# A change to a kernel

A Trainium2 kernel in raw Bass. Each change is traced through the code before it is run; then its result is given, and at the end why.

## The inputs

From the reference program:

~~~python
kernel_name = 'mk_vit_tower_d1_tok_img768_r4_33a39f'
~~~

The reference program's inputs, by name, type and shape:

~~~text
x: float32 [64, 224, 224, 3]
L0_tok_W: float32 [768, 192]
L0_tok_b: float32 [192]
L0_tok_class_token: float32 [192]
L0_tok_pos_emb: float32 [197, 192]
L0_attn_Wqkv: float32 [192, 576]
L0_attn_bqkv: float32 [576]
L0_attn_Wout: float32 [192, 192]
L0_attn_bout: float32 [192]
L0_ffn_gate_weight: float32 [16, 192]
L0_ffn_Wg: float32 [16, 768, 192]
L0_ffn_Wu: float32 [16, 768, 192]
L0_ffn_Wd: float32 [16, 192, 768]
L0_ffn_Ws_g: float32 [384, 192]
L0_ffn_Ws_u: float32 [384, 192]
L0_ffn_Ws_d: float32 [192, 384]
~~~

## The kernel

This version passes the check below. Parts that the changes do not touch are left out, as marked.

~~~python
from contextlib import ExitStack
import concourse.bass as bass
from concourse import mybir
ALU = mybir.AluOpType
ACT = mybir.ActivationFunctionType
AX = mybir.AxisListType
F32 = mybir.dt.float32
F32R = mybir.dt.float32r
BF16 = mybir.dt.bfloat16
F16 = mybir.dt.float16
I32 = mybir.dt.int32
P = 128
# ... lines 13 to 15 left out
TOK = GRID * GRID + 1
T1 = TOK - P
TILES = ((0, P), (P, T1))
D = 192
KH = D // 2
DPATCH = PATCH * PATCH * 3
KC = DPATCH // P
HEADS = 12
HH = HEADS // 2
# ... lines 25 to 27 left out
DH = D // HEADS
VW = KH + HH
EPS = 1e-5
N = IMAGES * TOK
E = 16
CAP = (N * 2 + E - 1) // E
NBLK = (N + P - 1) // P
NPAD = NBLK * P
CHUNKS = 8
F_EXP = 4 * D
FT = F_EXP // P
F_SH = F_EXP // 2
FS = F_SH // P
# ... lines 41 to 44 left out
assert CAP * CHUNKS == N and CAP == 4 * ST_N
def wait(eng, sem, value):
    if isinstance(value, int) and value <= 0:
        return
    eng.wait_ge(sem, value)
class SharedWeights:
    def __init__(self, nc, ctx):
        def sb(name, shape, dt=F32):
            return ctx.enter_context(nc.sbuf_tensor(name, shape, dt))
        self.raw = sb("w_raw", [P, 2, XT, F_SH])
        self.gu = sb("w_gu", [P, 2, WT, F_SH], F32R)
        self.d_raw = sb("wd_raw", [P, FS, D])
        self.d = sb("w_d", [P, FS, 2, D], F32R)
# ... lines 58 to 61 left out
def stage_a(nc, dram, ws):
    ctx = ExitStack()
    with ctx:
        def sb(name, shape, dt=F32):
            return ctx.enter_context(nc.sbuf_tensor(name, shape, dt))
        def sem(name):
            return ctx.enter_context(nc.semaphore(name))
# ... lines 69 to 75 left out
        bout = sb("bout", [P, D])
# ... lines 77 to 81 left out
        sel_sum = sb("sel_sum", [VW, KH])
        minus_half = sb("minus_half", [P, 2])
        of_head = sb("of_head", [KH, HH])
# ... lines 85 to 101 left out
        vz = [sb(f"vz{u}", [P, 2, HEADS, VW]) for u in range(2)]
# ... lines 103 to 106 left out
        o_raw = [sb(f"o_raw{u}", [VW, 2, TOK]) for u in range(2)]
        rec = sb("rec", [VW, 2, TOK])
# ... lines 109 to 114 left out
        tab = [sb(f"tab{u}", [P, 2, ROW]) for u in range(2)]
        x2T = [sb(f"x2T{u}", [KH, 2, TOK]) for u in range(2)]
        ex = sb("ex", [E, TOK])
        ex1 = sb("ex1", [E, TOK])
        sT = [sb(f"sT{u}", [E, TOK]) for u in range(2)]
        ps_max = [ctx.enter_context(nc.psum_tensor(f"ps_max{i}", [P, 512], F32)) for i in range(3)]
        ps_st = [ctx.enter_context(nc.psum_tensor(f"ps_st{i}", [P, 512], F32)) for i in range(2)]
# ... lines 122 to 127 stand in the diff
        const_dve = sem("const_dve")
        pad_out = sem("pad_out")
        cls_ld = sem("cls_ld")
        passed = sem("passed")
        pat_ld = [sem(f"pat_ld{u}") for u in range(2)]
        tok_ps = sem("tok_ps")
        h_ready = sem("h_ready")
# ... lines 135 to 144 left out
        kl_ready = sem("kl_ready")
# ... lines 146 to 158 left out
        st_ps = sem("st_ps")
        exp_done = sem("exp_done")
        sel_done = sem("sel_done")
        pv_ps = sem("pv_ps")
        pv_used = sem("pv_used")
# ... lines 164 to 174 left out
        x2T_ready = sem("x2T_ready")
# ... lines 176 to 190 left out
        UN = 9
# ... lines 192 to 205 left out
        def wait_apart(eng, s, value):
            wait(eng, s, value)
            if not isinstance(value, int):
# ... lines 209 to 211 left out
        def _(sp):
            for u in range(2):
                sp.dma_start(patches[u][:], dram["patches"][u]).then_inc(pat_ld[u], 16)
            for dst, src in ((w_tok[:], dram["tok_W"].rearrange("(c p) n -> p c n", p=P)),
# ... lines 216 to 218 left out
                             (bv[:], dram["bqkv"][None, 2 * D:3 * D].to_broadcast([P, D])),
                             (bout[:], dram["bout"][None, :].to_broadcast([P, D])),
                             (pos[:, 0, :], dram["pos"][0:P, :]),
                             (pos[0:T1, 1, :], dram["pos"][P:TOK, :]),
                             (tokb[:, 0, :], dram["tok_b"][None, :].to_broadcast([P, D])),
                             (tokb[:, 1, :], dram["tok_b"][None, :].to_broadcast([P, D]))):
# ... lines 225 to 234 left out
            def slot(s, u, a, b, c):
                v = 1 - u
                if b and not (isinstance(s, int) and s + 2 >= IMAGES):
# ... lines 238 to 243 left out
                base = (s - 1) * TOK
                if c:
                    wait_apart(sp, h2_ready, s)
                    sp.dma_start(dram["h2"][bass.ds(base, P), :], h2[v][:, 0, :]).then_inc(h2_out[v], 16)
                    sp.dma_start(dram["h2"][bass.ds(base + P, T1), :], h2[v][0:T1, 1, :]).then_inc(h2_out[v], 16)
                if a:
                    wait_apart(sp, st_ps, UN * s)
# ... lines 251 to 257 left out
                    wait_apart(sp, kl_ready, s + 2)
# ... lines 259 to 263 left out
                if c:
                    wait_apart(sp, x2T_ready, s)
                    sp.dma_start(dram["x2T"].rearrange("(k p) n -> p k n", p=KH)[:, :, bass.ds(base, TOK)], x2T[v][:])\
# ... lines 267 to 270 left out
                if c:
                    wait_apart(sp, sT_ready, s)
                    sp.dma_start(dram["sT"][:, bass.ds(base, TOK)], sT[v][:]).then_inc(sT_out[v], 16)
                    wait_apart(sp, tab_x, s)
                    wait_apart(sp, sc_ready, s)
                    sp.dma_start(dram["tab"][bass.ds(base, P), :], tab[v][:, 0, :]).then_inc(tab_out[v], 16)
                    sp.dma_start(dram["tab"][bass.ds(base + P, T1), :], tab[v][0:T1, 1, :]).then_inc(tab_out[v], 16)
# ... lines 278 to 285 left out
        def _(pool):
            made = [0]
            def made_one(ins):
                made[0] += 1
                ins.then_inc(const_pool, 1)
                pool.wait_ge(const_pool, made[0])
            for t, val in ((ident, 0.0), (minus_half, -0.5), (mv1, 0.0), (of_head, 1.0)):
                made_one(pool.memset(t[:], val))
            made_one(pool.affine_select(out=ident[:], in_=ident[:], compare_op=ALU.not_equal, fill=1.0, base=0,
                                        pattern=[[-1, P]], channel_multiplier=1))
            made_one(pool.affine_select(out=of_head[:], in_=of_head[:], compare_op=ALU.is_ge, fill=0.0, base=0,
                                        pattern=[[-DH, HH]], channel_multiplier=1))
            made_one(pool.affine_select(out=of_head[:], in_=of_head[:], compare_op=ALU.is_ge, fill=0.0,
                                        base=DH - 1, pattern=[[DH, HH]], channel_multiplier=-1))
            assert made[0] == CONST_EARLY
            for t, val in ((sel_sum, 0.0), (mask0, 0.0), (pad_scores, -1.0), (mv2, 0.0), (rec, 0.0),
                           (vz[0], 0.0), (vz[1], 0.0)):
                made_one(pool.memset(t[:], val))
            for u in range(2):
                made_one(pool.memset(q_rows[u][:].bitcast(F32), 0.0))
                made_one(pool.memset(k_rows[u][:].bitcast(F32), 1.0))
            made_one(pool.affine_select(out=sel_sum[:].rearrange("p (j d) -> p j d", j=HH),
                                        in_=sel_sum[:].rearrange("p (j d) -> p j d", j=HH),
                                        compare_op=ALU.not_equal, fill=1.0, base=-KH,
                                        pattern=[[-1, HH], [0, DH]], channel_multiplier=1))
            made_one(pool.affine_select(out=mask0[:], in_=mask0[:], compare_op=ALU.is_ge, fill=BIG, base=0,
                                        pattern=[[0, 2], [-1, P]], channel_multiplier=1))
            for u in range(2):
                ones = vz[u][:, :, :, KH:VW].rearrange("p t (a j) c -> p (t a) j c", a=2)
                made_one(pool.affine_select(out=ones, in_=ones, compare_op=ALU.not_equal, fill=1.0, base=0,
                                            pattern=[[0, 4], [1, HH], [-1, HH]], channel_multiplier=0))
            made_one(pool.tensor_copy(ident_bf[:], ident[:]))
            assert made[0] == CONST_POOL, made[0]
            pool.wait_ge(const_ld, 16 * CONST_LOADS)
            def slot(s, u, a, b, c):
                v = 1 - u
                if a:
                    wait(pool, var1_s, s + 2)
                    pool.tensor_tensor(rstd1[:], var1[:], minus_half[:], ALU.pow).then_inc(rstd1_s, 1)
# ... lines 325 to 331 stand in the diff
                if c:
                    wait(pool, var2_s, s)
                    pool.tensor_tensor(rstd2[:], var2[:], minus_half[:], ALU.pow).then_inc(rstd2_s, 1)
                if b:
                    for unit in range(UN):
                        g, part = divmod(unit, 3)
                        wait_apart(pool, exp_done, UN * s + unit + 1)
                        if part < 2:
                            hd = 4 * g + 2 * part
                            x = pt0[u][:, hd:hd + 2, 0:P]
# ... lines 342 to 345 left out
                        pool.affine_select(out=x, in_=x, compare_op=ALU.is_ge, fill=0.0, base=0,
                                           pattern=[[0, n], [1, w]], channel_multiplier=-1).then_inc(sel_done, 1)
# ... lines 348 to 352 left out
        def _(act):
            act.wait_ge(const_ld, 16 * CONST_LOADS)
            def slot(s, u, a, b, c):
                v = 1 - u
                def exps(g):
                    if g == 0:
                        wait(act, pv_ps, 2 * (s - 1))
                    for part in range(3):
                        unit = 3 * g + part
                        bank = st_banks[part]
                        wait(act, st_ps, UN * s + unit + 1)
                        if part < 2:
                            hd = 4 * g + 2 * part
                            act.activation(pt0[u][:, hd:hd + 2, :],
                                           bank[:, 0:2 * TP].rearrange("p (j t) -> p j t", j=2)[:, :, 0:TOK], ACT.Exp,
                                           scale=DH ** -0.5).then_inc(exp_done, 1)
                        else:
                            act.activation(pt1[u][0:T1, 4 * g:4 * g + 4, :],
                                           bank[0:T1, :].rearrange("p (j t) -> p j t", j=4)[:, :, P - 1 - T1:P - 1],
                                           ACT.Exp, scale=DH ** -0.5).then_inc(exp_done, 1)
                if a:
                    wait(act, xnT_ps, s + 2)
                    wait(act, v_ps, s)
                    act.activation(xnT[v][:], ps7[0:KH, 0:ST_N].rearrange("p (a t) -> p a t", a=2), ACT.Copy)\
                        .then_inc(xnT_ready, 1)
                if b:
                    wait(act, mT_ps, s + 1)
                    if not isinstance(s, int) or s >= 2:
                        wait(act, mrow_ld[u], (s - u) * 8)
                    act.activation(mT[u][:], ps_max[0][0:HEADS, 0:TOK], ACT.Copy, scale=-1.0).then_inc(mT_ready, 1)
                if a:
                    wait(act, q_ps, s + 2)
                    if not isinstance(s, int) or s >= 1:
# ... lines 386 to 391 left out
                    for half in range(2):
                        last = act.activation(k_h[v][:, half, :], ps7[0:KH, half * TOK:(half + 1) * TOK],
# ... lines 394 to 398 left out
                if c:
                    wait(act, x2T_ps, s)
                    if not isinstance(s, int) or s >= 3:
                        wait(act, x2T_out[v], (s - 1 - v) * 8)
                    act.activation(x2T[v][:], ps7[0:KH, 0:ST_N].rearrange("p (a t) -> p a t", a=2), ACT.Copy)\
                        .then_inc(x2T_ready, 1)
                if a:
                    if isinstance(s, int) and s == -1:
                        act.wait_ge(const_pool, CONST_POOL)
                    wait(act, k_ready, s + 2)
                    for j in range(PP):
                        last = act.activation(k_rows[v][0:32, :, j, 0:TOK], k_h[v][32 * j:32 * (j + 1)].bitcast(F32),
                                              ACT.Copy)
                    last.then_inc(krows_ready, 1)
                if b:
                    exps(2)
                def raw(half):
# ... lines 416 to 422 stand in the diff
                if c:
                    wait(act, lg_ps, s)
                    wait(act, ex1_s, s - 1)
                    act.activation(ex[:], ps5[0:E, 0:TOK], ACT.Exp, scale=-1.0).then_inc(lg_used, 1)
                if b:
                    raw(1)
                if c:
                    wait(act, sT_ps, s)
                    if not isinstance(s, int) or s >= 3:
                        wait(act, tab_out[v], (s - 1 - v) * 16)
                    for t, (_, n) in enumerate(TILES):
                        last = act.activation(tab[v][0:n, t, SC0:ROW], ps6[0:n, t * E:(t + 1) * E], ACT.Copy)
                    last.then_inc(sc_ready, 1)
            def split_weights():
                act.wait_ge(ws.loaded, 48)
                act.activation(ws.gu[:, :, 0:XT, :], ws.raw[:], ACT.Copy).then_inc(ws.high, 1)
                act.activation(ws.d[:, :, 0, :], ws.d_raw[:], ACT.Copy).then_inc(ws.high, 1)
            slots(act, slot, split_weights)
        @block.vector
        def _(dve):
# ... lines 443 to 463 left out
            def slot(s, u, a, b, c):
                v = 1 - u
                def reciprocals(half, i, w):
                    wait(dve, pv_used, 2 * i + half + 1)
                    if half == 0:
                        wait(dve, bc_ps, i)
                    last = vec.reciprocal(rec[KH:VW, half, :], o_raw[w][KH:VW, half, :])
                    if half == 1:
                        last.then_inc(rec_ready, 1)
                def maxima(lo, hi):
                    for m in range(lo, hi):
# ... lines 475 to 479 left out
                        vec.tensor_reduce(mx[0:n, t, 2 * pair:2 * pair + 2],
                                          ps_max[m % 3][0:n, 0:2 * TP].rearrange("p (j t) -> p j t", j=2)[:, :, 0:keys],
# ... lines 482 to 497 left out
                if c:
                    wait(dve, bc_ps, s)
                    wait(dve, wo_ps, s - 2)
                    vec.tensor_tensor(oT[v][:], o_raw[v][0:KH, :, :],
# ... lines 502 to 520 left out
                if c:
                    wait(dve, wo_ps, s)
                    if not isinstance(s, int) or s >= 3:
# ... lines 524 to 543 left out
                if c:
                    wait(dve, rstd2_s, s)
                    if not isinstance(s, int) or s >= 3:
# ... lines 547 to 551 left out
                if a:
                    low_part(k_l, k_h, ps7, bk, k_ready, kl_ready)
                    if isinstance(s, int) and s == -1:
                        dve.wait_ge(const_pool, CONST_POOL)
                    wait(dve, st_ps, UN * s)
# ... lines 557 to 564 left out
                    for t, (_, n) in enumerate(TILES):
                        for half in range(2):
                            dst = vz[v][0:n, t, half * HH:(half + 1) * HH, :].rearrange("p j c -> p (j c)")
                            dst = bass.AP(tensor=dst.tensor, offset=dst.offset,
                                          ap=[list(dst.ap[0]), [VW + DH, HH], [1, DH]])
                            col = t * D + half * KH
                            last = vec.tensor_tensor(dst, ps5[0:n, col:col + KH].rearrange("p (j d) -> p j d", j=HH),
                                                    bv[0:n, half * KH:(half + 1) * KH]
                                                    .rearrange("p (j d) -> p j d", j=HH), ALU.add)
                    last.then_inc(v_ready, 1)
                if c:
# ... lines 576 to 582 left out
                    if not isinstance(s, int) or s >= 3:
# ... lines 584 to 594 left out
        def _(pe):
# ... lines 596 to 604 left out
            def slot(s, u, a, b, c):
                v = 1 - u
                def embed(lo, hi):
                    for i in range(lo, hi):
                        t, k = divmod(i, KC)
                        t0, n = TILES[t]
                        if i == 0:
                            wait(pe, pat_ld[v], (s + 1 - v) * 8 + 16)
                            if isinstance(s, int) and s <= 1:
# ... lines 614 to 616 left out
                        last = mm(ps5[0:n, t * D:(t + 1) * D], patches[v][:, k, t0:t0 + n], w_tok[:, k, :],
                                  start=k == 0, stop=k == KC - 1)
                    if hi == 2 * KC:
                        last.then_inc(tok_ps, 1)
                def masked(m):
                    pair, t = divmod(m, 2)
                    half, j = divmod(pair, PP)
# ... lines 624 to 629 stand in the diff
                    mm(bank[0:n, 0:2 * TP].rearrange("p (j t) -> p j t", j=2)[:, :, t0:t0 + n], ident_bf[0:n, 0:n],
                       mask0[0:n, :, 0:n], start=False, stop=True).then_inc(mx_ps, 1)
                def sums():
                    wait(pe, rec_ready, s)
                    if isinstance(s, int) and s == 1:
                        wait(pe, ql_ready, s + 1)
                    else:
# ... lines 637 to 652 left out
                if isinstance(s, int) and s == 0:
# ... lines 654 to 657 left out
                for m in range(MX):
                    if b:
                        masked(m)
                    if a and m < 6:
                        embed(EMBED[m], EMBED[m + 1])
                    if c and m == 6:
                        sums()
                    if c and m in (8, 10):
# ... lines 666 to 675 stand in the diff
                    for t, (t0, n) in enumerate(TILES):
                        last = nc.tensor.transpose(ps_max[0][0:HEADS, t0:t0 + n], mx[0:n, t, :], ident[0:n, 0:n])
                    last.then_inc(mT_ps, 1)
                def project(which, bank, done):
                    for half in range(2):
                        for k in range(2):
                            col = which * D + half * KH
                            last = mm(bank[0:KH, half * TOK:(half + 1) * TOK], w_qkv[:, k, col:col + KH],
                                      xnT[v][:, k, :], start=k == 0, stop=k == 1)
                    last.then_inc(done, 1)
                def scores(g):
                    if g == 0:
                        wait(pe, mrow_ld[u], (s - u) * 8 + 16)
                        wait(pe, pv_used, 2 * s)
                    for part in range(3):
                        unit = 3 * g + part
                        bank = st_banks[part]
                        wait(pe, exp_done, UN * s + unit - 2)
                        if part < 2:
                            half, j = divmod(2 * g + part, PP)
                            last = mm(bank[:, 0:2 * TP], k_rows[u][:, half, j, 0:P], q_rows[u][:, half, j, :, :],
                                      start=True, stop=True)
                        else:
                            for i in range(2):
                                half, j = divmod(2 * g + i, PP)
                                last = mm(bank[0:T1, i * 2 * P:(i + 1) * 2 * P], k_rows[u][:, half, j, P:TOK],
                                          q_rows[u][:, half, j, :, TP - P:TP], start=i == 0, stop=i == 1)
                        last.then_inc(st_ps, 1)
                if a:
# ... lines 705 to 710 left out
                    project(1, ps7, k_ps)
# ... lines 712 to 720 left out
                            last = mm(ps5[0:n, t * D:(t + 1) * D], xnT[v][:, k, t0:t0 + n], w_qkv[:, k, 2 * D:3 * D],
                                      start=k == 0, stop=k == 1)
                    last.then_inc(v_ps, 1)
                if b:
                    scores(1)
                if c:
                    wait(pe, xn2_ready, s)
# ... lines 728 to 752 stand in the diff
                    if a:
                        wait(pe, v_ready, s + 2)
                    else:
                        wait(pe, h2_ready, s)
                    for k in range(2):
                        last = mm(ps5[0:E, 0:TOK], w_gate[:, k, :], x2T[v][:, k, :], start=k == 0, stop=k == 1)
                    last.then_inc(lg_ps, 1)
# ... lines 760 to 772 left out
CH = ST_N
SH_CHUNKS = N // CH
STEPS = 32
GT = (CAP + P - 1) // P
LAST = CAP - (GT - 1) * P
IDX_GROUPS = ((0, 3), (3, 6), (6, 9), (9, 12), (12, GT))
assert SH_CHUNKS == 2 * E and STEPS == 4 * (SH_CHUNKS // 4)
# ... lines 780 to 785 left out
def stage_s(nc, dram, idx_all, ws):
    ctx = ExitStack()
    with ctx:
        def sb(name, shape, dt=F32):
            return ctx.enter_context(nc.sbuf_tensor(name, shape, dt))
        def sem(name):
            return ctx.enter_context(nc.semaphore(name))
# ... lines 793 to 798 left out
        hidh = [sb(f"hidh{u}", [P, FS, CH], F32R) for u in range(2)]
        hidl = [sb(f"hidl{u}", [P, FS, CH], F32R) for u in range(2)]
        os_ = [sb(f"os{u}", [P, 4, D]) for u in range(2)]
        s1 = sb("s1", [P, CAP])
        hits = sb("hits", [P, CAP], BF16)
# ... lines 804 to 813 left out
        keep_run = sb("keep_run", [NBLK, E * P])
# ... lines 815 to 817 left out
        before = sb("before", [NBLK, 2 * E])
# ... lines 819 to 821 left out
        earlier = sb("earlier", [NBLK, NBLK])
        ones = sb("ones", [NBLK, NBLK])
        rank = sb("rank", [NBLK, E, P + 1], F16)
        slot_no = sb("slot_no", [NBLK, CAP], F16)
        ge = sb("ge", [NBLK, CAP], F16)
        onehot = sb("onehot", [NBLK, CAP], F16)
        jcol = sb("jcol", [P, GT])
# ... lines 829 to 833 left out
        ps_d = [ctx.enter_context(nc.psum_tensor(f"ps_d{i}", [P, 512], F32)) for i in range(2)]
        ps_i = [ctx.enter_context(nc.psum_tensor(f"ps_i{i}", [P, 512], F32)) for i in range(2)]
        wld = sem("wld")
        s_ld = sem("s_ld")
        cst = sem("cst")
# ... lines 839 to 847 left out
        hl_ready = sem("hl_ready")
# ... lines 849 to 860 left out
        thr_ld = sem("thr_ld")
        rk = sem("rk")
        rk_ps = sem("rk_ps")
        oh_ge = sem("oh_ge")
        oh_s = sem("oh_s")
        ix_ps = sem("ix_ps")
        ix_used = sem("ix_used")
# ... lines 868 to 873 stand in the diff
            if not isinstance(value, int):
                eng.sem_inc(passed, 1)
        def chunks(eng, chunk, middle):
            half = SH_CHUNKS // 2
            for lo_c, hi_c, second in ((0, half, False), (half, SH_CHUNKS, True)):
                start = lo_c
                if not second:
                    for c in range(2):
                        chunk(c, c % 2, False)
                    start = lo_c + 2
                stop = hi_c - 2 if second else hi_c
                with eng.Fori(0, (stop - start) // 2) as it:
                    for u in range(2):
                        chunk(it * 2 + (start + u), (start + u) % 2, second)
                if second:
                    for c in range(hi_c - 2, hi_c):
                        chunk(c, c % 2, True)
                else:
                    middle()
        block = ctx.enter_context(nc.Block())
        @block.sync
        def _(sp):
# ... lines 896 to 912 left out
            def chunk(c, u, second):
                more = not (isinstance(c, int) and c + 1 >= SH_CHUNKS)
                if not (isinstance(c, int) and c + 2 >= SH_CHUNKS):
                    wait_apart(sp, xl_ready, c + 1)
                    load_x(c + 2, u)
                if not (isinstance(c, int) and c == 0):
# ... lines 919 to 928 left out
            def middle():
                sp.wait_ge(thr_s, STEPS)
                sp.dma_start(dram["thr"], thr[0:P:CHUNKS, :].bitcast(F32)).then_inc(thr_st, 16)
                sp.wait_ge(thr_st, 16)
                sp.dma_start(thr_b[:], dram["thr"].rearrange("e one -> one e").to_broadcast([NBLK, E]))\
                    .then_inc(thr_ld, 16)
            chunks(sp, chunk, middle)
            for i in range(2):
                store(SH_CHUNKS - 1, 1, i)
            for u in range(2):
                sp.wait_ge(os_out[u], 64 * SH_CHUNKS // 2)
        @block.gpsimd
        def _(pool):
            made = [0]
            def made_one(ins):
                made[0] += 1
                ins.then_inc(cst, 1)
                pool.wait_ge(cst, made[0])
            made_one(pool.memset(same_expert[:], 1.0))
            v = same_expert[:].rearrange("p (e c) -> p e c", e=E)
            made_one(pool.affine_select(out=v, in_=v, compare_op=ALU.is_ge, fill=0.0, base=0,
                                        pattern=[[-CHUNKS, E], [0, CHUNKS]], channel_multiplier=1))
            made_one(pool.affine_select(out=v, in_=v, compare_op=ALU.is_ge, fill=0.0, base=CHUNKS - 1,
                                        pattern=[[CHUNKS, E], [0, CHUNKS]], channel_multiplier=-1))
            made_one(pool.memset(ones[:], 1.0))
# ... lines 954 to 971 stand in the diff
                    pool.wait_ge(xl_ready, 1)
                elif not isinstance(c, int) or c > 1:
                    wait(pool, hl_ready, FS * (c - 1))
                pool.tensor_tensor(xs[u][W64:P, 1, :], xr[u][W64:P, 1, :], xs[u][W64:P, 1, :].bitcast(F32),
                                   ALU.subtract).then_inc(x1_ready, 1)
                wait(pool, x1_ready, c + 1)
                pool.tensor_tensor(xs[u][:, 2, :], xr[u][:, 2, :], xs[u][:, 2, :].bitcast(F32), ALU.subtract)\
                    .then_inc(xl_ready, 1)
            def low(c, u, f):
                wait(pool, hh_ready, FS * c + f + 1)
                pool.tensor_tensor(hidl[u][:, f, :], prod[(u + f) % 2][:], hidh[u][:, f, :].bitcast(F32),
                                   ALU.subtract).then_inc(hl_ready, 1)
            split_x(0, 0)
            def chunk(c, u, second):
                if not (isinstance(c, int) and c + 1 >= SH_CHUNKS):
# ... lines 987 to 993 stand in the diff
                wait(act, xs_ld[u], (c - u) * 32 + 64)
                wait(act, g_ps, FS * (c - 1))
                act.activation(xs[u][:], xr[u][:], ACT.Copy).then_inc(xh_ready, 1)
            def silu(c, u, f):
                wait(act, g_ps, FS * c + f + 1)
                wait(act, prod_ready, FS * c + f - 1)
                act.activation(sg[(u + f) % 2][:], ps_g[(u + f) % 2][:, 0:CH], ACT.Silu).then_inc(sg_ready, 1)
            def high(c, u, f):
                wait(act, prod_ready, FS * c + f + 1)
                if f == 0:
                    wait(act, dn_ps, 4 * (c - 1))
                act.activation(hidh[u][:, f, :], prod[(u + f) % 2][:], ACT.Copy).then_inc(hh_ready, 1)
            high_x(0, 0)
            def chunk(c, u, second):
                if not (isinstance(c, int) and c + 1 >= SH_CHUNKS):
# ... lines 1009 to 1015 left out
            chunks(act, chunk, lambda: None)
        @block.vector
        def _(dve):
            vec = nc.vector
            vec.memset(thr[:], 0).then_inc(thr_init, 1)
            vec.memset(bitf[:], float(1 << 30)).then_inc(thr_init, 1)
            dve.wait_ge(thr_init, 2)
# ... lines 1023 to 1029 stand in the diff
                vec.tensor_tensor(cand[:], thr[:], biti[:], ALU.bitwise_or).then_inc(cand_s, 1)
                wait(dve, cand_s, k + 1)
                vec.tensor_scalar(hits[:], s1[:], cand[:].bitcast(F32), None, ALU.is_ge, ALU.add,
                                  accum_out=cnt[:]).then_inc(cnt_s, 1)
            def settle(k):
                wait(dve, cnt_ps, k + 1)
                vec.tensor_scalar(inc[:], ps_i[0][:, 0:1], CAP - 0.5, bitf[:], ALU.is_ge, ALU.mult)\
                    .then_inc(inc_s, 1)
# ... lines 1038 to 1043 left out
            def product(c, u, f):
                wait(dve, sg_ready, FS * c + f + 1)
                wait(dve, hl_ready, FS * c + f - 1)
                vec.tensor_tensor(prod[(u + f) % 2][:], sg[(u + f) % 2][:], ps_u[(u + f) % 2][:, 0:CH], ALU.mult)\
                    .then_inc(prod_ready, 1)
            def outputs(c, u, i):
                for t in range(2 * i, 2 * i + 2):
                    n = TILES[t % 2][1]
                    wait(dve, dn_ps, 4 * c + t + 1)
                    if t == 0:
                        wait(dve, hs_ld[u], (c - u) * 32 + 64)
                        if not isinstance(c, int) or c >= 2:
# ... lines 1056 to 1058 left out
            def make_list(j):
                wait(dve, ix_ps, NG * j)
                wait(dve, list_s, j)
                vec.tensor_scalar(ge[:], slot_no[:], lo[:, bass.ds(j, 1)], None, ALU.is_ge).then_inc(oh_ge, 1)
                wait(dve, oh_ge, j + 1)
                vec.scalar_tensor_tensor(onehot[:], slot_no[:], hi[:, bass.ds(j, 1)], ge[:], ALU.is_lt, ALU.mult)\
                    .then_inc(oh_s, 1)
            def take(j, u, g):
                t0, t1 = IDX_GROUPS[g]
                wait(dve, ix_ps, NG * j + g + 1)
                bank = ps_i[(u + g) % 2]
                for t in range(t0, t1):
                    n, c0 = rows_of(t), (t - t0) * (P + 1)
                    vec.tensor_scalar(junk[0:n, t, :], bank[0:n, c0:c0 + P], jcol[0:n, t:t + 1], None, ALU.is_le,
                                      ALU.add, accum_out=bcol[0:n, t:t + 1])
                n = rows_of(t1 - 1)
                vec.tensor_copy(acol[0:n, t0:t1],
                                bank[0:n, 0:(t1 - t0) * (P + 1)].rearrange("p (t b) -> p t b", b=P + 1)[:, :, P])\
                    .then_inc(ix_used, 1)
            def write_list(j):
                wait(dve, ix_used, NG * (j + 1) + 1)
                vec.scalar_tensor_tensor(idx_all[:, bass.ds(j * GT, GT)], acol[:], float(P), bcol[:], ALU.mult,
                                         ALU.add).then_inc(list_s, 1)
            def chunk(c, u, second):
                has_out = not (isinstance(c, int) and c == 0)
# ... lines 1084 to 1108 left out
                        outputs(c - 1, 1 - u, 1)
                    settle(2 * c + 1)
                    halve(2 * c + 1)
            def middle():
                n = [0]
                def step(ins):
                    n[0] += 1
                    ins.then_inc(rk, 1)
# ... lines 1117 to 1122 stand in the diff
                for run, op, o in ((g_run, ALU.is_gt, 0), (e_run, ALU.is_equal, E)):
                    step(vec.tensor_tensor(m3, s2[:], per_block, op))
                    step(vec.tensor_tensor_scan(run[:], keep_run[:], mask[:], 0.0, ALU.mult, ALU.add))
                    step(vec.tensor_copy(tots[:, o:o + E], run[:].rearrange("p (e b) -> p e b", e=E)[:, :, P - 1]))
                dve.wait_ge(rk_ps, 1)
                step(vec.tensor_copy(before[:], ps_i[1][0:NBLK, 0:2 * E]))
                step(vec.tensor_scalar(need[:], ps_i[1][0:NBLK, 2 * E:3 * E], -1.0, float(CAP), ALU.mult, ALU.add))
                step(vec.tensor_tensor(lo[:], before[:, E:2 * E], need[:], ALU.min))
                step(vec.tensor_tensor(lo[:], lo[:], before[:, 0:E], ALU.add))
                g3 = g_run[:].rearrange("p (e b) -> p e b", e=E)
                e3 = e_run[:].rearrange("p (e b) -> p e b", e=E)
                step(vec.tensor_tensor(g3, g3, before[:, 0:E, None].to_broadcast([NBLK, E, P]), ALU.add))
                step(vec.tensor_tensor(e3, e3, before[:, E:2 * E, None].to_broadcast([NBLK, E, P]), ALU.add))
                step(vec.tensor_tensor(e3, e3, need[:, :, None].to_broadcast([NBLK, E, P]), ALU.min))
                step(vec.tensor_tensor(rank[:, :, 0:P], g3, e3, ALU.add))
                step(vec.tensor_copy(hi[:], rank[:, :, P - 1]))
                step(vec.memset(bcol[:], 0.0))
                vec.memset(acol[:], 0.0).then_inc(ix_used, 1)
                dve.wait_ge(ix_used, 1)
            chunks(dve, chunk, middle)
            for i in range(2):
                outputs(SH_CHUNKS - 1, 1, i)
        @block.tensor
        def _(pe):
# ... lines 1147 to 1153 stand in the diff
                wait(pe, prod_ready, FS * c + f - 1)
                for m, bank in ((0, ps_g), (1, ps_u)):
                    for wt, xt in PASSES:
                        last = mm(bank[(u + f) % 2][:, 0:CH], w_gu[:, m, wt, f * P:(f + 1) * P], xs[u][:, xt, :],
                                  start=wt == 0, stop=wt == WT - 1)
                last.then_inc(g_ps, 1)
            def down(c, u, i):
                for t in range(2 * i, 2 * i + 2):
                    t0, n = TILES[t % 2]
                    cols = slice(i * TOK + t0, i * TOK + t0 + n)
                    wait(pe, hl_ready, FS * c + FS)
                    wait(pe, os_ready, 4 * c + t - 1)
                    for k in range(FS):
                        for i_, (hid, part) in enumerate(((hidh, 0), (hidh, 1), (hidl, 0))):
                            last = mm(ps_d[t % 2][0:n, 0:D], hid[u][:, k, cols], w_d[:, k, part, :],
                                      start=k == 0 and i_ == 0, stop=k == FS - 1 and i_ == 2)
# ... lines 1170 to 1173 left out
            def lists(j, u, g):
# ... lines 1175 to 1178 left out
                for t in range(t0, t1):
                    n, c0 = rows_of(t), (t - t0) * (P + 1)
                    last = mm(ps_i[(u + g) % 2][0:n, c0:c0 + P + 1], onehot[:, t * P:t * P + n],
                              rank[:, bass.ds(j, 1), :].rearrange("p e b -> p (e b)"), start=True, stop=True)
                last.then_inc(ix_ps, 1)
            def chunk(c, u, second):
                has_out = not (isinstance(c, int) and c == 0)
# ... lines 1186 to 1205 left out
            def middle():
                pe.wait_ge(rk, 6)
                mm(ps_i[1][0:NBLK, 0:2 * E], earlier[:], tots[:], start=True, stop=True)
                mm(ps_i[1][0:NBLK, 2 * E:4 * E], ones[:], tots[:], start=True, stop=True).then_inc(rk_ps, 1)
                pe.wait_ge(rk, 16)
            chunks(pe, chunk, middle)
            for i in range(2):
                down(SH_CHUNKS - 1, 1, i)
def stage_e(nc, dram, idx_all):
    ctx = ExitStack()
    with ctx:
        def sb(name, shape, dt=F32):
            return ctx.enter_context(nc.sbuf_tensor(name, shape, dt))
        def sem(name):
            return ctx.enter_context(nc.semaphore(name))
        CT = 3
        CHN = GT // CT
        FIRST = [c * CT * P for c in range(CHN)] + [CAP]
        CMAX = CAP - FIRST[CHN - 1]
# ... lines 1225 to 1231 left out
        xT = [sb(f"xT{u}", [P, XT, CAP], F32R) for u in range(2)]
# ... lines 1233 to 1244 left out
        ps_d = [ctx.enter_context(nc.psum_tensor(f"eps_d{i}", [P, 512], F32)) for i in range(2)]
        ps_t = [ctx.enter_context(nc.psum_tensor(f"eps_t{i}", [P, 512], F32)) for i in range(2)]
        cst = sem("e_cst")
# ... lines 1248 to 1265 left out
        hl_ready = sem("ehl_ready")
# ... lines 1267 to 1270 left out
        def wait_apart(eng, s, value):
            wait(eng, s, value)
            if not isinstance(value, int):
                eng.sem_inc(passed, 1)
        def order():
# ... lines 1276 to 1291 left out
            assert turn == GT and nxt == GT
# ... lines 1293 to 1296 left out
        def is_first(e, c, f):
            return isinstance(e, int) and e == 0 and c == 0 and f == 0
# ... lines 1299 to 1327 left out
        def _(pool):
            made = [0]
            def made_one(ins):
                made[0] += 1
                ins.then_inc(cst, 1)
                pool.wait_ge(cst, made[0])
            made_one(pool.memset(ident[:], 0.0))
            made_one(pool.affine_select(out=ident[:], in_=ident[:], compare_op=ALU.not_equal, fill=1.0, base=0,
                                        pattern=[[-1, P]], channel_multiplier=1))
            made_one(pool.memset(xg[0][:, GT - 1, :], 0.0))
            made_one(pool.memset(xg[1][:, GT - 1, :], 0.0))
# ... lines 1339 to 1348 left out
            def scatter(e, u, t):
                if t == 0:
                    wait(pool, idxs_ready, e + 1)
                    if not isinstance(e, int) or e >= 1:
# ... lines 1353 to 1371 left out
            def expert(e, u, more, more2):
                last_down = None
                for kind, c, t in order():
                    if kind == "gu" and c == 0 and not (isinstance(e, int) and e == 0) and t == 0:
# ... lines 1376 to 1383 left out
                    elif kind == "dn" and not (isinstance(e, int) and e == 0):
                        last_down = (e - 1, 1 - u, t)
                    elif kind == "ga" and more2:
                        gather(e + 2, u, t)
                    elif kind == "wd" and more:
# ... lines 1389 to 1395 left out
        def _(act):
            def high_x(e, u, t):
                wait(act, tr_ps, GT * e + t + 1)
                n = rows_of(t)
                act.activation(xT[u][:, :, t * P:t * P + n],
                               ps_t[(u + t) % 2][:, 0:XT * P].rearrange("p (k t) -> p k t", k=XT)[:, :, 0:n],
                               ACT.Copy).then_inc(xh_ready, 1)
            def high_d(e, u):
                wait(act, d_ld, 16 * (e + 1))
                wait(act, dn_ps, GT * (e - 1))
                act.activation(w_d[u][:, :, 0, :], wd_raw[:], ACT.Copy).then_inc(dh_ready, 1)
            def high(back, e, c, f):
                n = UNITS * (e - back) + FT * c + f
                wait(act, prod_ready, n + 1)
                act.activation(hidh[c % 2][:, f, 0:size(c)], prod[f % 2][:, 0:size(c)], ACT.Copy)\
                    .then_inc(hh_ready, 1)
            def low_y(e, u, t):
# ... lines 1413 to 1417 left out
                act.activation(y_low[(u + t) % 2][0:n, :], ps_d[(u + t) % 2][0:n, D:2 * D], ACT.Copy,
# ... lines 1419 to 1422 left out
            def expert(e, u, more, more2):
                for kind, c, t in order():
# ... lines 1425 to 1433 left out
                    elif kind == "dn" and c == 0:
                        low_y(e, u, t)
                    elif kind == "dn" and not (isinstance(e, int) and e == 0):
                        low_y(e - 1, 1 - u, t)
                    elif kind == "tr" and more:
                        high_x(e + 1, 1 - u, t)
                    elif kind == "wd" and more:
# ... lines 1441 to 1446 left out
        def _(dve):
            vec = nc.vector
            def copy_g(e, u):
                if not isinstance(e, int) or e >= 2:
                    wait_apart(dve, gathered[u], (e - u) * (16 * GT // 2))
                vec.tensor_copy(idx_g[u][:], idx_all[:, bass.ds(e * GT, GT)]).then_inc(idxg_ready, 1)
# ... lines 1453 to 1470 left out
            def product(e, c, f):
                wait(dve, sg_ready, UNITS * e + FT * c + f + 1)
                wait(dve, hl_ready, UNITS * e + FT * c + f - 1)
                vec.tensor_tensor(prod[f % 2][:, 0:size(c)], sg[f % 2][:, 0:size(c)], ps_u[f % 2][:, 0:size(c)],
                                  ALU.mult).then_inc(prod_ready, 1)
            def low(back, e, c, f):
                wait(dve, hh_ready, UNITS * (e - back) + FT * c + f + 1)
                vec.tensor_tensor(hidl[c % 2][:, f, 0:size(c)], prod[f % 2][:, 0:size(c)],
                                  hidh[c % 2][:, f, 0:size(c)].bitcast(F32), ALU.subtract).then_inc(hl_ready, 1)
            def scaled(e, u, t):
                n = rows_of(t)
                if t == 0:
                    wait(dve, score_ready, e + 1)
                    if not isinstance(e, int) or e >= 1:
# ... lines 1485 to 1496 left out
            dve.wait_ge(cst, 4)
# ... lines 1498 to 1500 left out
            def expert(e, u, more, more2):
                for kind, c, t in order():
                    if kind == "gu":
                        n = UNITS * e + FT * c + t
                        if c == 0 and t == 0 and not (isinstance(e, int) and e == 0):
# ... lines 1506 to 1512 left out
                        if (c, t) == (0, 4):
                            if more2:
                                copy_g(e + 2, u)
                            if not isinstance(e, int) or e >= 2:
                                wait_apart(dve, scattered[u], (e - u) * (16 * GT // 2))
                            vec.tensor_copy(idx_s[u][:], idx_all[:, bass.ds(e * GT, GT)]).then_inc(idxs_ready, 1)
                    elif kind == "dn" and c == 0:
                        scaled(e, u, t)
                    elif kind == "dn" and not (isinstance(e, int) and e == 0):
                        scaled(e - 1, 1 - u, t)
                    elif kind == "tr" and more:
# ... lines 1524 to 1531 left out
        def _(pe):
            mm = nc.tensor.matmul
            pe.wait_ge(cst, 4)
# ... lines 1535 to 1543 left out
            def down(e, u, t):
                c = min(t // CT, CHN - 1)
                wait(pe, hl_ready, UNITS * e + FT * (c + 1))
# ... lines 1547 to 1551 left out
                bank = ps_d[(u + t) % 2]
                for k in range(FT):
                    mm(bank[0:n, 0:2 * D], hidh[c % 2][:, k, cols], w_d[u][:, k].rearrange("p h n -> p (h n)"),
                       start=k == 0, stop=False)
                    last = mm(bank[0:n, 0:D], hidl[c % 2][:, k, cols], w_d[u][:, k, 0, :],
# ... lines 1557 to 1560 left out
            def expert(e, u, more, more2):
                for kind, c, t in order():
                    if kind == "gu":
# ... lines 1564 to 1569 left out
                        for m, bank in ((0, ps_g), (1, ps_u)):
                            for wt, xt in PASSES:
                                last = mm(bank[t % 2][:, 0:size(c)], w_gu[:, m, wt, t * P:(t + 1) * P],
                                          xT[u][:, xt, FIRST[c]:FIRST[c + 1]], start=wt == 0, stop=wt == WT - 1)
                        last.then_inc(gu_ps, 1)
                    elif kind == "dn" and c == 0:
                        down(e, u, t)
                    elif kind == "dn" and not (isinstance(e, int) and e == 0):
                        down(e - 1, 1 - u, t)
                    elif kind == "tr" and more:
# ... lines 1580 to 1584 left out
def program(nc, dram):
    with nc.sbuf_tensor("idx_all", [P, E * GT], I32) as idx_all:
        with ExitStack() as ctx:
            ws = SharedWeights(nc, ctx)
            stage_a(nc, dram, ws)
            stage_s(nc, dram, idx_all, ws)
        stage_e(nc, dram, idx_all)
def layouts(i):
# ... lines 1593 to 1600 left out
    return {
# ... lines 1602 to 1604 left out
        "Wout": a["L0_attn_Wout"], "bout": a["L0_attn_bout"], "gateT": a["L0_ffn_gate_weight"].T,
# ... lines 1606 to 1608 left out
        "WsdT": a["L0_ffn_Ws_d"].reshape(D, FS, P).transpose(2, 1, 0),
# ... lines 1610 to 1625 left out
~~~

## The check

Each version is built for the chip and then run in the instruction-level simulator with its race detector on. The run must end, and the outputs must be finite and agree with the reference within bounds. A version can fail by a data race, a semaphore race, a deadlock, NaN or inf, wrong values, a read of memory that it has not written, or a refusal by the build. The simulator fills memory that was never written with NaN and refuses most reads of bytes that still belong to an earlier tile.

## Change 1, to the kernel above

~~~diff
--- before.py
+++ after.py
@@ -122,6 +122,7 @@
         ps5 = ctx.enter_context(nc.psum_tensor("ps5", [P, 512], F32))
         ps6 = ctx.enter_context(nc.psum_tensor("ps6", [P, 512], F32))
         ps7 = ctx.enter_context(nc.psum_tensor("ps7", [P, 512], F32))
+        pv_banks = (ps_max[1], ps_st[0])
         st_banks = (ps_st[0], ps_st[1], ps_max[2])
         const_ld = sem("const_ld")
         const_pool = sem("const_pool")
@@ -325,7 +326,6 @@
                 if b:
                     wait(pool, h_ready, s + 1)
                     wait(pool, h2_ready, s - 1)
-                    bo = bout[:, None, :].to_broadcast([P, 2, D])
                     pool.tensor_tensor(h_res[u][:, 0, :], h[u][:, 0, :], bout[:], ALU.add)
                     pool.tensor_tensor(h_res[u][0:T1, 1, :], h[u][0:T1, 1, :], bout[0:T1, :], ALU.add)\
                         .then_inc(hres_ready, 1)
@@ -416,7 +416,7 @@
                     wait(act, pv_ps, 2 * s + half + 1)
                     if half == 0:
                         wait(act, oT_ready, s - 1)
-                    act.activation(o_raw[u][:, half, :], (ps7, ps_st[0])[half][0:VW, 0:TOK], ACT.Copy)\
+                    act.activation(o_raw[u][:, half, :], pv_banks[half][0:VW, 0:TOK], ACT.Copy)\
                         .then_inc(pv_used, 1)
                 if b:
                     raw(0)
@@ -624,6 +624,8 @@
                     t0, n = TILES[t]
                     bank = ps_max[m % 3]
                     wait(pe, mx_red, MX * s + m - 2)
+                    if m == 1:
+                        wait(pe, pv_used, 2 * s - 1)
                     for head in range(2):
                         mm(bank[0:n, head * TP:(head + 1) * TP], q_rows[u][0:KH, half, j, head, t0:t0 + n],
                            k_rows[u][0:KH, half, j, :], start=head == 0, stop=False)
@@ -666,10 +668,10 @@
                         out_projection((m - 8) // 2)
                 if a:
                     wait(pe, xn_ready, s + 2)
-                    if c:
-                        wait(pe, pv_used, 2 * s - 1)
+                    if isinstance(s, int) and s < 2:
+                        wait(pe, kl_ready, s + 1)
                     else:
-                        wait(pe, kl_ready, s + 1)
+                        wait(pe, x2T_ready, s - 1)
                     transposes(ps7, xn, TILES).then_inc(xnT_ps, 1)
                 if b:
                     wait(pe, mx_red, MX * (s + 1))
@@ -728,25 +730,24 @@
                     if a:
                         wait(pe, kl_ready, s + 2)
                     else:
-                        wait(pe, pv_used, 2 * s - 1)
+                        wait(pe, x2T_ready, s - 1)
                     transposes(ps7, tab[v], TILES).then_inc(x2T_ps, 1)
                 if b:
                     scores(2)
                 def weighted(half):
-                    wait(pe, sel_done, UN * s + (6 if half == 0 else UN))
-                    bank = (ps7, ps_st[0])[half]
+                    bank = pv_banks[half]
                     for j in range(HH):
                         hd = half * HH + j
+                        if hd == HH:
+                            wait(pe, sel_done, UN * s + 7)
+                        elif hd % 4 == 0:
+                            wait(pe, sel_done, UN * s + 3 * (hd // 4 + 1))
                         mm(bank[0:VW, 0:TOK], vz[u][:, 0, hd, :], pt0[u][:, hd, :], start=j == 0, stop=False)
                         last = mm(bank[0:VW, P:TOK], vz[u][0:T1, 1, hd, :], pt1[u][0:T1, hd, :],
                                   start=False, stop=j == HH - 1)
                     last.then_inc(pv_ps, 1)
                 if b:
                     wait(pe, v_ready, s + 1)
-                    if c:
-                        wait(pe, x2T_ready, s)
-                    else:
-                        wait(pe, kl_ready, s + 2)
                     weighted(0)
                 if c:
                     wait(pe, x2T_ready, s)
@@ -868,6 +869,7 @@
         list_s = sem("list_s")
         passed = sem("passed_s")
         CST = 12
+        CST_EARLY = 6
         NG = len(IDX_GROUPS)
         def wait_apart(eng, s, value):
             wait(eng, s, value)
@@ -954,18 +956,7 @@
             made_one(pool.memset(earlier[:], 1.0))
             made_one(pool.affine_select(out=earlier[:], in_=earlier[:], compare_op=ALU.is_gt, fill=0.0, base=0,
                                         pattern=[[1, NBLK]], channel_multiplier=-1))
-            made_one(pool.memset(keep_run[:], 1.0))
-            k = keep_run[:].rearrange("p (e b) -> p e b", e=E)
-            made_one(pool.affine_select(out=k, in_=k, compare_op=ALU.not_equal, fill=0.0, base=0,
-                                        pattern=[[0, E], [1, P]], channel_multiplier=0))
-            made_one(pool.iota(rank[:, :, P:P + 1], pattern=[[0, E], [0, 1]], base=0, channel_multiplier=1,
-                               allow_small_or_imprecise_dtypes=True))
-            made_one(pool.iota(slot_no[:], pattern=[[1, CAP]], base=0, channel_multiplier=0,
-                               allow_small_or_imprecise_dtypes=True))
-            made_one(pool.iota(jcol[:], pattern=[[P, GT]], base=0, channel_multiplier=1,
-                               allow_small_or_imprecise_dtypes=True))
-            made_one(pool.memset(idx_all[:], 0))
-            assert made[0] == CST
+            assert made[0] == CST_EARLY
             def split_x(c, u):
                 wait(pool, xh_ready, c + 1)
                 if isinstance(c, int) and c == 1:
@@ -987,7 +978,21 @@
                     split_x(c + 1, 1 - u)
                 for f in range(FS):
                     low(c, u, f)
-            chunks(pool, chunk, lambda: None)
+            def middle():
+                wait(pool, hl_ready, FS * SH_CHUNKS // 2)
+                made_one(pool.memset(keep_run[:], 1.0))
+                k = keep_run[:].rearrange("p (e b) -> p e b", e=E)
+                made_one(pool.affine_select(out=k, in_=k, compare_op=ALU.not_equal, fill=0.0, base=0,
+                                            pattern=[[0, E], [1, P]], channel_multiplier=0))
+                made_one(pool.iota(rank[:, :, P:P + 1], pattern=[[0, E], [0, 1]], base=0, channel_multiplier=1,
+                                   allow_small_or_imprecise_dtypes=True))
+                made_one(pool.iota(slot_no[:], pattern=[[1, CAP]], base=0, channel_multiplier=0,
+                                   allow_small_or_imprecise_dtypes=True))
+                made_one(pool.iota(jcol[:], pattern=[[P, GT]], base=0, channel_multiplier=1,
+                                   allow_small_or_imprecise_dtypes=True))
+                made_one(pool.memset(idx_all[:], 0))
+                assert made[0] == CST
+            chunks(pool, chunk, middle)
         @block.scalar
         def _(act):
             def high_x(c, u):
@@ -1023,7 +1028,6 @@
             vec.tensor_copy(biti[:], bitf[:]).then_inc(bit_s, 1)
             dve.wait_ge(bit_s, 1)
             dve.wait_ge(s_ld, 16 * E)
-            dve.wait_ge(cst, CST)
             def count(k):
                 wait(dve, thr_s, k)
                 wait(dve, bit_s, k + 1)
@@ -1117,6 +1121,7 @@
                     dve.wait_ge(rk, n[0])
                 s2v = s2[:].rearrange("p e b -> p (e b)")
                 dve.wait_ge(wld, 16)
+                dve.wait_ge(cst, CST)
                 dve.wait_ge(thr_ld, 16)
                 per_block = thr_b[:, :, None].to_broadcast([NBLK, E, P])
                 m3 = mask[:].rearrange("p (e b) -> p e b", e=E)
@@ -1147,7 +1152,7 @@
             mm = nc.tensor.matmul
             pe.wait_ge(ws.gu_low, 1)
             pe.wait_ge(ws.d_low, 1)
-            pe.wait_ge(cst, CST)
+            pe.wait_ge(cst, CST_EARLY)
             def hidden(c, u, f):
                 if f == 0:
                     wait(pe, xl_ready, c + 1)
~~~

### Trace

**Step 1. The hunks, in order.**
- `pv_banks = (ps_max[1], ps_st[0])`: a new name over two existing PSUM tensors.
- Pool in stage A: the `bo` view is deleted.
- Act `raw(half)`: reads `pv_banks[half]`. Half 0 moves from `ps7` to `ps_max[1]`.
- PE `masked(m)`: at `m == 1` a wait on `pv_used` for `2*s - 1` is added.
- PE, the xn transposes into `ps7`: the wait is `kl_ready` for integer `s < 2`, else `x2T_ready` at `s - 1`. The `pv_used` wait is gone.
- PE, the x2T transposes into `ps7`: without `a`, the wait is `x2T_ready` at `s - 1`, not `pv_used`.
- PE `weighted`: writes `pv_banks`. One `sel_done` wait per half becomes two, at hd = 0 and 4 and at hd = 6 and 8, and the `x2T_ready`/`kl_ready` wait before `weighted(0)` goes.
- Stage S: `CST_EARLY = 6`. Six Pool constants move into Pool's `middle()`, DVE's wait on `CST` moves into its `middle()`, and PE waits for `CST_EARLY` only.

**Step 2. `ps_max[1]` as an output bank, entering.** Is a reader of the maxima still on `ps_max[1]` when `weighted(0)` writes it? `masked` uses `ps_max[m % 3]`, and DVE reads it in `tensor_reduce`. Before the mT transposes, PE executes `wait(pe, mx_red, MX * (s + 1))`, so every reduction of slot s has finished. `weighted(0)` stands later in the same PE stream. The mT transposes use `ps_max[0]`, and scores use `ps_st[0]`, `ps_st[1]` and `ps_max[2]`. Printed lines put nothing else in `ps_max[1]`. That `mx_red` wait closes entry.

**Step 3. `ps_max[1]`, leaving.** Act's `raw(0)` waits for `pv_ps` at `2*s + 1`, then increments `pv_used`. The first rewrite of the bank is `masked(1)` of the next slot, and m = 4, 7 and so on follow it. At slot 1 the new wait asks for 1, which is `raw(0)` of slot 0. At slot 5 it asks for 9: eight increments from slots 0 to 3, wait satisfied by... slots 0 to 4 give ten, the ninth being `raw(0)` of slot 4. At slot 0 the value is -1 and `wait` returns. Act is strict FIFO by the Trainium skill's TensorE page, so the count names that one copy. Slot IMAGES has no `b` and writes nothing there.

Could this wait deadlock? `raw(0)` of slot s-1 needs `pv_ps` from that slot's `weighted(0)` and `oT_ready` at s-2. Both come before PE's `masked(1)` of slot s. Act's earlier waits in slot s-1 (`x2T_ps`, `k_ready`, exps) are also served by slot s-1 work. There is no cycle in the printed lines.

**Step 4. Operands and accumulation in the new bank.** The output is `bank[0:VW, 0:TOK]`, with VW = 96 + 6 = 102 partitions, in one 512-column fp32 bank. The first matmul has `start=j == 0` over the whole 0:TOK. By the PSUM page such a matmul clears the bits of the bank over the quadrants written, so residue of the masked scores does not add in. The second matmul covers columns from P on and accumulates. The next `masked` again begins with `start=head == 0`. No other group is open in that bank meanwhile, so this closes.

**Step 5. `sel_done`, head by head.** Pool gives nine increments per slot, three per group of four heads, the third being the `pt1` part.
- hd = 0 waits for 9s+3: units 0 to 2, heads 0 to 3.
- hd = 4 waits for 9s+6: heads 4 to 7.
- hd = 6 equals HH, takes the first branch and waits for 9s+7. Heads 6 and 7 need only 6.
- hd = 8 waits for 9s+9: heads 8 to 11.

Why 7? `weighted(1)` writes `ps_st[0]`, which is `st_banks[0]`, and unit 6 (g = 2, part 0) is the last score there. Pool's seventh select waits for `exp_done` at 9s+7, so Act has read the bank before PE overwrites it. Units 7 and 8 live in `ps_st[1]` and `ps_max[2]`, which `weighted(1)` does not touch. The old guarantee that all nine are done before PE enters the next slot survives through hd = 8, so `masked(2)` on `ps_max[2]` stays safe.

**Step 6. `ps7` without the attention output.** The users left in a slot are xnT, the k projection, and x2T. Printed lines show the k reads by Act and by `low_part`, then `kl_ready`; x2T is read by Act, then `x2T_ready`.
- xn transposes: slot -1 waits for 0. Slot 0 waits for `kl_ready` 1 and slot 1 for 2, the right last use, since slot 0 has no `c`. Slot 2 waits for `x2T_ready` 1, slot 1's copy. That copy followed transposes which themselves waited for `kl_ready` `s + 2`.
- x2T transposes with `a`: unchanged. Slots IMAGES-1 and IMAGES wait for `x2T_ready` `s - 1`, the previous slot's copy, the bank's last reader.

Would a traced slot with s = 1 slip into the x2T branch? The driver loop is left out. The passing `if isinstance(s, int) and s == 1:` in `sums` treats slot 1 as an integer, which supports that it is peeled.

**Step 7. The removed wait before `weighted(0)`.** It guarded only `ps7`, which `weighted` no longer uses. Logits keep their own `wait(pe, x2T_ready, s)`. For s = 0 without `c`, the dropped `kl_ready` 2 returns at slot 1's xn transposes. `bo` had no use in the printed lines.

**Step 8. Stage S counts.** The early Pool constants are `same_expert` memset and two selects, `ones`, `earlier` memset and one select: 6, as asserted. `middle` adds `keep_run` twice, `rank`, `slot_no`, `jcol` and `idx_all`: 12. Each waits for its predecessor through `made_one`, so the two `keep_run` steps are ordered. `hl_ready` at `FS * SH_CHUNKS // 2` = 3 * 16 = 48 equals Pool's own increments from chunks 0 to 15, so the wait ends. Pool's `middle` waits on no engine beyond that, and DVE's `CST` wait cannot close a cycle.

**Step 9. Readers of the late constants.** `keep_run` is first read in DVE's `tensor_tensor_scan`, after `dve.wait_ge(cst, CST)`. `slot_no`, `jcol` and `idx_all` serve `make_list`, `take` and `write_list`, the list work. Lines 1084 to 1108, which call it, are left out, but it needs `lo` and `hi` from `middle`. DVE's printed `count` and `settle` touch none of the six.

PE reads the extra column of `rank` in `lists`. It waits for `rk` 16, and DVE counts `rk` only after the `cst` wait, so Pool's iota is ordered transitively. PE reads `earlier`, `ones` and presumably `same_expert`, all within the first six. `idx_all`'s zeroing precedes every list write through the same wait.

**Step 10. Weighing.** No fault was found. The riskiest new access is `weighted(0)` into `ps_max[1]` against the next slot's `masked(1)`. `wait(pe, pv_used, 2 * s - 1)` closes it, with `mx_red` closing the entry. Remaining doubt lies in left-out lines: the banks of `sums` and the output projection, and the slot driver. The forecast is that the version passes.

Verdict before the run: it passes the check (chance of passing: 91 in 100).

### Result

The version passed the check.

## Why change 1 passed

A near version failed with a data race:

~~~text
PsumBankConflict: PSUM bank conflict (core 0): PE WRITE(ps_st0) and the earlier Activation READ(ps_st0) both use PSUM bank 3, partitions 0-31, and nothing orders them: the earlier instruction is Activation instruction #24 and engine PE is only synchronized with Activation instructions through #20.
Prior Instruction I-808 : ACT Activation wait:S[st_ps]>=7 out=[dt.float32@pt0_0_set+1576:[[2364, 128], [1, 394]]] in=[dt.float32@ps_st0_set:[[512, 128], [198, 2], [1, 197]], 0, 0.25, 0] func=ActivationFunctionType.Exp  update:S[exp_done]++1
[cut]
~~~

From that version to this one:

~~~diff
--- before.py
+++ after.py
@@ -327,5 +327,4 @@
                     wait(pool, h_ready, s + 1)
                     wait(pool, h2_ready, s - 1)
-                    bo = bout[:, None, :].to_broadcast([P, 2, D])
                     pool.tensor_tensor(h_res[u][:, 0, :], h[u][:, 0, :], bout[:], ALU.add)
                     pool.tensor_tensor(h_res[u][0:T1, 1, :], h[u][0:T1, 1, :], bout[0:T1, :], ALU.add)\
@@ -740,5 +739,7 @@
                     for j in range(HH):
                         hd = half * HH + j
-                        if j == 0 or hd % 4 == 0:
+                        if hd == HH:
+                            wait(pe, sel_done, UN * s + 7)
+                        elif hd % 4 == 0:
                             wait(pe, sel_done, UN * s + 3 * (hd // 4 + 1))
                         mm(bank[0:VW, 0:TOK], vz[u][:, 0, hd, :], pt0[u][:, hd, :], start=j == 0, stop=False)
~~~

The easiest place to break was `weighted(1)`. It writes `pv_banks[1]`, which is `ps_st[0]`, and that is also `st_banks[0]`, the score bank of units 0, 3 and 6.

Its first head is hd = HH = 6. For data, heads 6 and 7 need `sel_done` only at 9s+6, but unit 6's scores sit in the same bank until Act's Exp has read them. This version uses `wait(pe, sel_done, UN * s + 7)`. Pool's seventh select first passes `wait_apart(pool, exp_done, UN * s + unit + 1)` with unit 6, so that Exp has finished before PE writes.

The near version had `if j == 0 or hd % 4 == 0`. At hd = 6 it gave 9s + 3·(6//4+1) = 9s+6, one short. PE's own `wait(pe, exp_done, UN * s + unit - 2)` reaches only 9s+6 at unit 8. The message names the pair: a PE write to `ps_st0` against Act's read after `wait:S[st_ps]>=7`, unit 6 of slot 0. Its rule is that two engines on one PSUM bank and the same partitions must be ordered; the Trainium skill's PSUM page states the same hazard.

The other bank, `ps_max[1]`, the new one, is entered after `wait(pe, mx_red, MX * (s + 1))` and left under `wait(pe, pv_used, 2 * s - 1)`.

On a chip. No chip run of this version is shown, and a pass in the simulator leaves that open.

The trace in hindsight. The forecast was right. Step 5 decided it: it asked "Why 7?" and traced 9s+7 to the Exp of unit 6 on `ps_st[0]`, exactly the pair in the near version's message. The recount agrees: the ninth `pv_used` is `raw(0)` of slot 4, Pool has 6 early and 12 total constants, `hl_ready` is 3·16 = 48, and `rk` reaches 16. Step 10 ranked `ps_max[1]` as the riskiest access; no run shows a failure there. Step 2 (other users of `ps_max[1]`), Step 6 (slot 1 as an integer) and Step 9 (list calls, `same_expert`) rested partly on left-out lines; the pass settles these for the simulator only.

To carry over. When one wait for a whole group is split into finer waits, check each count against the last reader of the PSUM bank being written as well as against the data being read; here the bank needed 9s+7 where the data needed 9s+6.
